# A change to a kernel

A Trainium2 kernel in Tile. Each change is traced through the code before it is run; then its result is given, and at the end why.

## The inputs

The reference program's inputs, by name, type and shape:

~~~text
x: float32 [6250, 256]
src: int32 [206250]
dst: int32 [206250]
L0_gnn_W: float32 [256, 64]
L0_gnn_Wl: float32 [4, 64]
L0_gnn_Wr: float32 [4, 64]
L0_gnn_b: float32 [64]
L0_mix_t: float32 [4]
L0_mix_w_qkv: float32 [256, 384]
L0_mix_mem_kv: float32 [2, 4, 32, 4]
L0_mix_w_out: float32 [128, 256]
L0_mix_b_out: float32 [256]
L0_mix_g_out: float32 [256]
L0_mix_g_pre: float32 [256]
L0_ffn_router_w: float32 [8, 256]
L0_ffn_w1: float32 [8, 256, 256]
L0_ffn_b1: float32 [8, 256]
L0_ffn_w2: float32 [8, 256, 256]
L0_ffn_b2: float32 [8, 256]
~~~

## The kernel

This version passes the check below. Parts that the changes do not touch are left out, as marked.

~~~python
from contextlib import ExitStack
import concourse.bass as bass
import concourse.tile as tile
from concourse import mybir
from concourse._compat import with_exitstack
from concourse.masks import make_identity
F32 = mybir.dt.float32
F16 = mybir.dt.float16
BF16 = mybir.dt.bfloat16
I32 = mybir.dt.int32
AF = mybir.ActivationFunctionType
OP = mybir.AluOpType
AX = mybir.AxisListType
PSUM = bass.MemoryType.PSUM
P = 128
GT = 4
U = 2
CB = 16
BW = 2 * CB
OWN = 4097
PB = 16
CPT = 35
CW = 36
S = 4
SN = P // S
GC = 12
CELLS = ((1, 11), (0, 11), (0, 12), (0, 12))
# ... lines 28 to 50 left out
):
    nc = tc.nc
    N, D = x.shape
    (NE,) = src.shape
    FO = gnn_W.shape[1]
    H = gnn_Wl.shape[0]
    HF = H * FO
    _, MH, DH, NM = mem_kv.shape
    HID = MH * DH
    NX, _, FF = w1.shape
    DC = D // P
    FC = FF // P
    assert D == HF == 2 * P and HID == P
    NT = -(-N // P)
    NPAD = NT * P
    last = N - (NT - 1) * P
    EC = -(-NE // P)
    e_full, e_rest = divmod(NE, P)
    NBT = -(-EC // CB)
    NST = -(-EC // BW)
    NQ = -(-NT // U)
    NB = NQ + NQ % 2
    BB = min(CB, 512 // NB)
    assert BW % BB == 0 and U == 2
    mean = NE * last / N
    CPL = min(CPT, -(-int(mean + 4 * mean ** 0.5) // P))
    TW = H + FO + 1
    VW = HF + H
    CS = CPT // S
    assert CS * S <= CPT and CS * (S - 1) - 1 + GC == CPT
    KW = 2 * HID + 1
    O_TAB = 3 * HID
    O_EL = O_TAB + H + FO
    PW = O_EL + H
    assert NPAD > N and PW <= 512 and last > 0
    groups = [(t0, min(GT, NT - t0)) for t0 in range(0, NT, GT)]
    sizes, rest = [], NT
# ... lines 88 to 93 left out
    cp = ctx.enter_context(tc.tile_pool(name="const", bufs=1))
    ident = cp.tile([P, P], F32, name="ident")
    make_identity(nc, ident)
    identb = cp.tile([P, P], BF16, name="identb")
    nc.vector.tensor_copy(identb, ident)
    iota_i = cp.tile([P, P], I32, name="iota_i")
    nc.gpsimd.iota(iota_i, pattern=[[1, P]], base=0, channel_multiplier=0)
    iota_f = cp.tile([P, P], F32, name="iota_f")
    nc.vector.tensor_copy(iota_f, iota_i)
    iota_b = cp.tile([P, P], BF16, name="iota_b")
    nc.vector.tensor_copy(iota_b, iota_i)
    iota_h = cp.tile([P, P], F16, name="iota_h")
    nc.vector.tensor_copy(iota_h, iota_i)
    piota_i = cp.tile([P, 1], I32, name="piota_i")
    nc.gpsimd.iota(piota_i, pattern=[[0, 1]], base=0, channel_multiplier=1)
    piota = cp.tile([P, 1], F32, name="piota")
    nc.vector.tensor_copy(piota, piota_i)
    ones = cp.tile([P, P], F32, name="ones")
    nc.vector.memset(ones, 1.0)
    eps_t = cp.tile([P, 1], F32, name="eps_t")
    nc.vector.memset(eps_t, 1e-5)
    stats = cp.tile([P, NT, 2], F32, name="stats")
    rstd = cp.tile([P, NT], F32, name="rstd")
    el = cp.tile([P, NT, H], F32, name="el")
    elw = cp.tile([P, NT, S, 3, H], BF16, name="elw")
    nc.gpsimd.memset(elw, 0.0)
    grid = cp.tile([P, NQ, NBT, 2, 2], F16, name="grid")
    ntot = cp.tile([NQ, NBT], F32, name="ntot")
    count = cp.tile([P, NQ, U, S], F32, name="count")
    quarter = cp.tile([P, U, S, NBT], F16, name="quarter")
    for u in range(U):
        for i in range(S):
            nc.gpsimd.memset(quarter[:, u, i], float((u + 1) * S + i))
    lack = cp.tile([P, GC, S, 2], F32, name="lack")
    for i in range(S):
        nc.gpsimd.memset(lack[:, :, i], float(P + SN * i))
    lo = cp.tile([P, U, 1 + CW], I32, name="lo")
    nc.gpsimd.memset(lo, 0)
    ones16 = cp.tile([P, P], F16, name="ones16")
    nc.vector.memset(ones16, 1.0)
    upto = cp.tile([P, P], F16, name="upto")
    nc.vector.tensor_scalar(upto, iota_f, piota, -1.0, op0=OP.is_le, op1=OP.mult)
    upto_own = cp.tile([P, P], F16, name="upto_own")
    nc.vector.tensor_scalar(upto_own, iota_f, piota, float(OWN), op0=OP.is_equal, op1=OP.mult)
    nc.vector.tensor_tensor(upto_own, upto_own, upto, op=OP.add)
    less_own = cp.tile([P, 1], F32, name="less_own")
    nc.vector.memset(less_own, -float(OWN))
    flag = cp.tile([1, 1], I32, name="flag")
    table = tc.dram_tile([NPAD, TW], F32, name="table")
    eltab = tc.dram_tile([NPAD, H], F32, name="eltab")
    base_y = tc.dram_tile([NPAD, D], F32, name="base_y")
    def load_rows(dst_tile, source, t0, n, rows):
        full = n if (t0 + n) * P <= rows else n - 1
        if full < n:
            nc.vector.memset(dst_tile[:, full, :], 0.0)
        if full:
            nc.sync.dma_start(
                out=dst_tile[:, :full, :],
                in_=source[t0 * P:(t0 + full) * P, :].rearrange("(t p) d -> p t d", p=P),
            )
        if full < n:
            r = rows - (t0 + full) * P
            nc.sync.dma_start(out=dst_tile[:r, full, :], in_=source[(t0 + full) * P:rows, :])
    def row_of(pool, source, n, name):
        t = pool.tile([P, n], F32, name=name)
        nc.scalar.dma_start(
            out=t, in_=bass.AP(tensor=source.tensor, offset=source.offset, ap=[[0, P], [1, n]])
        )
        return t
    def load_ids(pool, name, s_ap, pad):
        t_i = pool.tile([P, EC], I32, name=name)
        if e_rest:
            nc.vector.memset(t_i[:, EC - 1:EC], pad)
            nc.sync.dma_start(
                out=t_i[:e_rest, EC - 1:EC],
                in_=s_ap[e_full * P:NE].rearrange("(p o) -> p o", o=1),
            )
        nc.sync.dma_start(
            out=t_i[:, :e_full], in_=s_ap[:e_full * P].rearrange("(p c) -> p c", p=P)
        )
        return t_i
    def load_edges(pool):
        return load_ids(pool, "src_i", src, NB * U * P), load_ids(pool, "dst_i", dst, N)
    def pairs(ap):
        names = "abcd"[:len(ap.shape) - 2]
        spaced = " ".join(names)
        return ap.rearrange(f"p {spaced} (n two) -> p {spaced} n two", two=2)
    qx = ExitStack()
    qp = qx.enter_context(tc.tile_pool(name="mixq", bufs=1, side="right"))
    qw = qx.enter_context(tc.tile_pool(name="mixw", bufs=2, side="right"))
    kx = ExitStack()
    kp = kx.enter_context(tc.tile_pool(name="mixk", bufs=1, side="right"))
    mps_ctx = ExitStack()
    mps = mps_ctx.enter_context(tc.tile_pool(name="mixp", bufs=1, space=PSUM))
    sx = ExitStack()
    sp = sx.enter_context(tc.tile_pool(name="sort", bufs=1))
    sps = sx.enter_context(tc.tile_pool(name="sortp", bufs=1, space=PSUM))
    delta = sp.tile([NB, NB], F16, name="delta")
    nc.vector.tensor_scalar(delta, iota_f[:NB, :NB], piota[:NB], None, op0=OP.is_equal)
    starts = sp.tile([NB, BW // CB, CB, 2], F32, name="starts")
    nc.vector.memset(starts, 1.0)
    nc.vector.memset(starts[:, :, 0:1, 0:1], 0.0)
    one_none = sp.tile([P, 2], F16, name="one_none")
    nc.vector.memset(one_none, 0.0)
    nc.vector.memset(one_none[:, 0:1], 1.0)
    bid = sp.tile([P, EC, 2], F16, name="bid")
    va = sp.tile([P, EC, 2], F16, name="va")
    vb = sp.tile([P, EC, 2], F16, name="vb")
    with tc.tile_pool(name="ids", bufs=1) as lp:
        src_i, dst_i = load_edges(lp)
        t_i = lp.tile([P, EC], I32, name="t_i")
        t_i2 = lp.tile([P, EC], I32, name="t_i2")
        def twice(a):
            return a[:, :, None].to_broadcast([P, EC, 2])
        nc.vector.tensor_single_scalar(t_i, src_i, 8, op=OP.logical_shift_right)
        nc.vector.tensor_copy(bid, twice(t_i))
        nc.vector.tensor_single_scalar(t_i2, dst_i, 2, op=OP.logical_shift_right)
        nc.gpsimd.tensor_copy(va, twice(t_i2))
        nc.vector.tensor_scalar(
            dst_i, dst_i, 3, 9, op0=OP.bitwise_and, op1=OP.logical_shift_left
        )
        nc.vector.tensor_single_scalar(src_i, src_i, U * P - 1, op=OP.bitwise_and)
        nc.vector.scalar_tensor_tensor(
            t_i, src_i, float(P), dst_i, op0=OP.add, op1=OP.add
        )
        nc.gpsimd.tensor_copy(vb, twice(t_i))
    wcat = kp.tile([P, DC, PW], F32, name="wcat")
    nc.scalar.dma_start(out=wcat[:, :, :3 * HID], in_=w_qkv.rearrange("(c p) f -> p c f", p=P))
    nc.scalar.dma_start(
        out=wcat[:, :, O_TAB + H:O_EL], in_=gnn_W.rearrange("(c p) f -> p c f", p=P)
    )
    wlr = kp.tile([2 * H, FO], F32, name="wlr")
    nc.scalar.dma_start(out=wlr[:H, :], in_=gnn_Wr)
    nc.scalar.dma_start(out=wlr[H:, :], in_=gnn_Wl)
    gpre = kp.tile([P, DC], F32, name="gpre")
    nc.scalar.dma_start(
        out=gpre, in_=g_pre.rearrange("(c p) -> p c", p=P), allow_slow_non_contiguous=True
    )
    brow = row_of(qp, b_out, D, "brow")
    grow = row_of(qp, g_out, D, "grow")
    wo = kp.tile([P, D], F32, name="wo")
    nc.scalar.dma_start(out=wo, in_=w_out)
    mk = kp.tile([P, NM], F32, name="mk")
    nc.scalar.dma_start(out=mk, in_=mem_kv[0].rearrange("h d m -> (h d) m"))
    mv = kp.tile([P, NM], F32, name="mv")
    nc.scalar.dma_start(out=mv, in_=mem_kv[1].rearrange("h d m -> (h d) m"))
    lr_ps = mps.tile([FO, 2 * H], F32, name="tp")
    nc.tensor.transpose(lr_ps, wlr, ident[:2 * H, :2 * H])
    lrT = kp.tile([FO, 2 * H], F32, name="lrT")
    nc.scalar.copy(lrT, lr_ps)
    for c in range(DC):
        wt_ps = mps.tile([FO, P], F32, name="tp")
        nc.tensor.transpose(wt_ps, wcat[:, c, O_TAB + H:O_EL], ident)
        wT = qw.tile([FO, P], F32, name="wT")
        nc.scalar.copy(wT, wt_ps)
        wlr_ps = mps.tile([P, 2 * H], F32, name="pr")
        nc.tensor.matmul(wlr_ps, lhsT=wT, rhs=lrT, start=True, stop=True)
        nc.scalar.copy(wcat[:, c, O_TAB:O_TAB + H], wlr_ps[:, :H])
        nc.scalar.copy(wcat[:, c, O_EL:PW], wlr_ps[:, H:])
        nc.vector.tensor_scalar(
            wcat[:, c, :3 * HID], wcat[:, c, :3 * HID], gpre[:, c:c + 1], None, op0=OP.mult
        )
    q_all = qp.tile([P, NT, HID], F32, name="q_all")
    kv = kp.tile([P, NT, KW], F32, name="kv")
    nc.gpsimd.memset(kv[:, :, KW - 1:KW], 1.0)
    kmax = kp.tile([P, HID], F32, name="kmax")
    def xn_of():
        return qw.tile([P, D], F32, name="xn")
    def project(t0, n):
        xt = qw.tile([P, GT, D], F32, name="xt")
        load_rows(xt, x, t0, n, N)
        root = float(D) ** -0.5
        for j in range(n):
            nc.scalar.activation(
                xn_of(), xt[:, j, :], AF.Copy, scale=1.0 / D, accum_out=stats[:, t0 + j, 0:1]
            )
        mroot = qw.tile([P, GT], F32, name="mroot")
        nc.scalar.activation(mroot[:, :n], stats[:, t0:t0 + n, 0], AF.Copy, scale=-root)
        for j in range(n):
            nc.scalar.activation(
                xn_of(), xt[:, j, :], AF.Square, scale=root, bias=mroot[:, j:j + 1],
                accum_out=stats[:, t0 + j, 1:2],
            )
        var = stats[:, t0:t0 + n, 1]
        rs = rstd[:, t0:t0 + n]
        nc.scalar.activation(rs, var, AF.Sqrt, bias=eps_t)
        nc.vector.reciprocal(rs, rs)
        rn = qw.tile([P, GT], F32, name="rn")
        nc.scalar.activation(rn[:, :n], var, AF.Sqrt, scale=float(D))
        nc.vector.tensor_mul(rn[:, :n], rn[:, :n], rs)
        nc.vector.tensor_scalar_max(rn[:, :n], rn[:, :n], 1e-12)
        nc.vector.reciprocal(rn[:, :n], rn[:, :n])
        nc.vector.tensor_scalar_mul(rn[:, :n], rn[:, :n], float(D) ** 0.5)
        shift = qw.tile([P, GT], F32, name="shift")
# ... lines 288 to 290 left out
        tab = qw.tile([P, GT, TW - 1 + H], F32, name="tab")
        for j in range(n):
# ... lines 293 to 297 left out
            xT_ps = mps.tile([P, DC, P], F32, name="tp")
            for c in range(DC):
                nc.tensor.transpose(xT_ps[:, c, :], xn[:, c * P:(c + 1) * P], ident)
            xT = qw.tile([P, DC, P], F32, name="xT")
            nc.scalar.copy(xT, xT_ps)
            pr = mps.tile([P, PW], F32, name="pr")
# ... lines 304 to 311 left out
            nc.scalar.copy(tab[:, j, :], pr[:, O_TAB:PW])
        nc.gpsimd.tensor_copy(el[:, t0:t0 + n, :], tab[:, :n, TW - 1:])
        nc.gpsimd.memset(tab[:, :n, TW - 1:TW], 1.0)
        nc.sync.dma_start(
            out=table[t0 * P:(t0 + n) * P, :].rearrange("(t p) f -> p t f", p=P),
# ... lines 317 to 319 left out
    sw = sw_ctx.enter_context(tc.tile_pool(name="sortw", bufs=2))
    def flat(t):
        return t.rearrange("p a b -> p (a b)")
    def sort_batch(t):
# ... lines 324 to 326 left out
        ends = [min(w, a + CB) for a in range(0, w, CB)]
        nb = len(ends)
        bs = slice(t * (BW // CB), t * (BW // CB) + nb)
        def two(a, n):
            return a[:, :, None, :].to_broadcast([a.shape[0], w, n, 2])
        def row(a, n):
            return pairs(a)[:, None].to_broadcast([a.shape[0], w, n, 2])
        ob = sw.tile([P, BW, NB], F16, name="ob")
# ... lines 335 to 338 left out
        n_ps = sps.tile([NB, BW, 2], F32, name="n_ps")
# ... lines 340 to 343 left out
        inc = sw.tile([NB, BW, 2], F16, name="inc")
        nc.vector.tensor_tensor_scan(
            flat(inc[:, :w]), starts.rearrange("q b c two -> q (b c two)")[:, :2 * w],
            flat(n_ps[:, :w]), 0.0, op0=OP.mult, op1=OP.add,
        )
        if w == BW:
# ... lines 350 to 356 left out
        ahead = sw.tile([NB, BW, NB], F16, name="ahead", bufs=1)
# ... lines 358 to 360 left out
        r_ps = sps.tile([P, BW // BB, 512], F32, name="r_ps")
        for i, a in enumerate(range(0, w, BB)):
            z = min(w, a + BB)
            part = r_ps[:, i, :(z - a) * NB]
            nc.tensor.matmul(part, lhsT=upto_own, rhs=flat(ob[:, a:z]), start=True, stop=False)
            nc.tensor.matmul(
                part, lhsT=ones16[:NB, :], rhs=flat(ahead[:, a:z]), start=False, stop=True
            )
        rank = sw.tile([P, BW], F32, name="rank")
# ... lines 370 to 382 left out
        rank2 = sw.tile([P, BW, 2], F16, name="rank2")
# ... lines 384 to 386 left out
        rv = sw.tile([P, BW, 2, NB], F16, name="rv")
# ... lines 388 to 391 left out
        ohp = sw.tile([P, BW, P], F16, name="ohp")
# ... lines 393 to 395 left out
        g_ps = sps.tile([P, BW // CB, 2, NB], F32, name="g_ps")
# ... lines 397 to 409 left out
    def context():
# ... lines 411 to 414 left out
        km_ps = mps.tile([HID, P], F32, name="tp")
        nc.tensor.transpose(km_ps, kmax, ident)
        kcol = kp.tile([P, 2], F32, name="kcol")
        nc.vector.tensor_reduce(kcol[:, 0:1], km_ps, axis=AX.X, op=OP.max)
        nc.vector.tensor_reduce(kcol[:, 1:2], mk, axis=AX.X, op=OP.max)
        kmc = kp.tile([P, 1], F32, name="kmc")
        nc.vector.tensor_max(kmc, kcol[:, 0:1], kcol[:, 1:2])
        kr_ps = mps.tile([P, HID], F32, name="tp")
        nc.tensor.transpose(kr_ps, kmc.to_broadcast([P, P]), ident)
        krow = kp.tile([P, HID], F32, name="krow")
        nc.vector.tensor_copy(krow, kr_ps)
        nkm = kp.tile([P, 1], F32, name="nkm")
        nc.vector.tensor_scalar_mul(nkm, kmc, -1.0)
        emk = kp.tile([P, NM], F32, name="emk")
        nc.scalar.activation(emk, mk, AF.Exp, bias=nkm)
        mm_ps = mps.tile([NM, 2, P], F32, name="tp")
        nc.tensor.transpose(mm_ps[:, 0, :], emk, ident)
        nc.tensor.transpose(mm_ps[:, 1, :], mv, ident)
        memT = kp.tile([NM, 2, P + 1], F32, name="memT")
        nc.vector.memset(memT, 1.0)
        nc.vector.tensor_copy(memT[:, :, :P], mm_ps)
        ctx_ps = mps.tile([P, HID + 1], F32, name="pr")
        nc.tensor.matmul(ctx_ps, lhsT=memT[:, 0, :P], rhs=memT[:, 1, :], start=True, stop=False)
        yield
        for t0, n in groups:
            kk = kv[:, t0:t0 + n, :HID]
            nc.gpsimd.tensor_sub(kk, kk, krow[:, None, :].to_broadcast([P, n, HID]))
            nc.scalar.activation(kk, kk, AF.Exp)
            for t in range(t0, t0 + n):
                rows = P if t < NT - 1 else last
                nc.tensor.matmul(
                    ctx_ps, lhsT=kv[:rows, t, :HID], rhs=kv[:rows, t, HID:KW],
                    start=False, stop=(t == NT - 1),
                )
            yield
        rden = kp.tile([P, 1], F32, name="rden")
        nc.vector.reciprocal(rden, ctx_ps[:, HID:HID + 1])
        nc.vector.tensor_scalar_mul(rden, rden, float(DH) ** -0.5)
        cbd = kp.tile([P, HID], F32, name="cbd")
# ... lines 454 to 457 left out
        cT_ps = mps.tile([P, HID], F32, name="tp")
        nc.tensor.transpose(cT_ps, cbd, ident)
        cT = kp.tile([P, HID], F32, name="cT")
        nc.scalar.copy(cT, cT_ps)
        cw_ps = mps.tile([P, D], F32, name="pr")
# ... lines 463 to 465 left out
    cw = qp.tile([P, D], F32, name="cw")
# ... lines 467 to 472 left out
    elp = kp.tile([P, NT, 3, H], BF16, name="elp")
    rest = kp.tile([P, NT, H], F32, name="rest")
    nc.vector.tensor_copy(elp[:, :, 0, :], el)
    nc.vector.tensor_tensor(rest, el, elp[:, :, 0, :], op=OP.subtract)
    nc.vector.tensor_copy(elp[:, :, 1, :], rest)
    nc.vector.tensor_tensor(rest, rest, elp[:, :, 1, :], op=OP.subtract)
    nc.vector.tensor_copy(elp[:, :, 2, :], rest)
    for i in range(S):
# ... lines 481 to 489 left out
    over = cp.tile([NQ, 1], F32, name="over")
    nc.vector.tensor_reduce(over, ntot, axis=AX.X, op=OP.max)
    nc.vector.tensor_single_scalar(over, over, float(P), op=OP.is_gt)
    f_ps = sps.tile([1, 1], F32, name="n_ps")
    nc.tensor.matmul(f_ps, lhsT=over, rhs=ones[:NQ, 0:1], start=True, stop=True)
    flag_f = cp.tile([1, 2], F32, name="flag_f")
# ... lines 496 to 498 left out
    mps_ctx.close()
    gate = []
    def later(ins):
        tc.add_manual_dep(
            ins.ins, gate[0].ins.name,
            mybir.DependencyInfo(mybir.DependencyClass.NoSync, mybir.DependencyReason.DATA),
        )
    def attention():
        up = qp.tile([P, NT], F32, name="up")
        nc.vector.tensor_scalar_add(up, rstd, 1.0)
        mr = qp.tile([P, NT], F32, name="mr")
        nc.vector.tensor_mul(mr, stats[:, :, 0], rstd)
        for t0, n in groups:
            q_g = q_all[:, t0:t0 + n, :]
            qq = q_g.rearrange("p t (h d) -> p t h d", h=MH)
            qm = qw.tile([P, GT, MH], F32, name="qm")
            later(nc.vector.tensor_reduce(qm[:, :n], qq, axis=AX.X, op=OP.max))
            nc.vector.tensor_sub(qq, qq, qm[:, :n, :, None].to_broadcast([P, n, MH, DH]))
            nc.scalar.activation(q_g, q_g, AF.Exp)
            nc.vector.tensor_reduce(qm[:, :n], qq, axis=AX.X, op=OP.add)
            nc.vector.reciprocal(qm[:, :n], qm[:, :n])
            nc.vector.tensor_mul(qq, qq, qm[:, :n, :, None].to_broadcast([P, n, MH, DH]))
            yield
            o_g = qw.tile([P, GT, D], F32, name="o_g")
            ss = qw.tile([P, GT], F32, name="ss")
            for j in range(n):
                qT_ps = yps.tile([P, P], F32, name="y_ps")
                nc.tensor.transpose(qT_ps, q_all[:, t0 + j, :], ident)
                qT = qw.tile([P, P], F32, name="qT")
                nc.scalar.copy(qT, qT_ps)
                o_ps = yps.tile([P, D], F32, name="y_ps")
                nc.tensor.matmul(o_ps, lhsT=qT, rhs=cw, start=True, stop=True)
                nc.vector.tensor_add(o_g[:, j, :], o_ps, brow)
                sq = qw.tile([P, D], F32, name="sq")
# ... lines 533 to 538 left out
            xt = qw.tile([P, GT, D], F32, name="xt")
            load_rows(xt, x, t0, n, N)
            for j in range(n):
                t = t0 + j
                later(nc.vector.tensor_scalar(
                    xt[:, j, :], xt[:, j, :], up[:, t:t + 1], mr[:, t:t + 1],
                    op0=OP.mult, op1=OP.subtract,
                ))
                nc.vector.scalar_tensor_tensor(
# ... lines 548 to 556 left out
    W = {}
    def open_experts():
        fp = fx.enter_context(tc.tile_pool(name="ffn", bufs=1, side="right"))
        w1s = fp.tile([P, NX, DC, FF], F32, name="w1s")
        w2s = fp.tile([P, NX, FC, D], F32, name="w2s")
        b1r = fp.tile([NX * FC, P], F32, name="b1r")
        nc.sync.dma_start(out=b1r, in_=b1.rearrange("e (c p) -> (e c) p", p=P))
        rws = fp.tile([NX, D], F32, name="rws")
        nc.sync.dma_start(out=rws, in_=router_w)
        b2s = fp.tile([NX, D], F32, name="b2s")
# ... lines 567 to 571 left out
        desc = fp.tile([P, NX], F32, name="desc")
        nc.vector.tensor_scalar(desc, iota_f[:, :NX], -1.0, float(NX), op0=OP.mult, op1=OP.add)
        b1s = fp.tile([P, NX * FC], F32, name="b1s")
        rwT = fp.tile([P, DC, NX], F32, name="rwT")
        b1_ps = yps.tile([P, NX * FC], F32, name="y_ps")
        nc.tensor.transpose(b1_ps, b1r, ident[:NX * FC, :NX * FC])
        nc.vector.tensor_copy(b1s, b1_ps)
        for c in range(DC):
            rw_ps = yps.tile([P, NX], F32, name="y_ps")
# ... lines 581 to 584 left out
        W["fw"] = fx.enter_context(tc.tile_pool(name="ffnw", bufs=1, side="right"))
    results = []
    def finish_steps(hps, yps, x2, t0, n, rows_left, gb, more=None):
# ... lines 588 to 592 left out
        def rows_at(t, k):
            return slice(t * P, (t + k) * P) if isinstance(t, int) else bass.ds(t * P, k * P)
        def front():
            yt = fw.tile([P, GT, D], F32, name="yt")
# ... lines 597 to 603 left out
            em = fw.tile([P, GT, D], F32, name="em")
            nc.vector.tensor_scalar_min(em[:, :n, :], xg, 0.0)
            nc.scalar.activation(em[:, :n, :], em[:, :n, :], AF.Exp)
            nc.vector.scalar_tensor_tensor(
                em[:, :n, :], em[:, :n, :], -1.0, yt[:, :n, :], op0=OP.add, op1=OP.add
            )
            nc.vector.scalar_tensor_tensor(xg, xg, 0.0, em[:, :n, :], op0=OP.max, op1=OP.add)
            mv2 = fw.tile([P, GT, 2], F32, name="mv2")
            for j in range(n):
                bn = fw.tile([P, 6], F32, name="bn2", bufs=4)
                nc.vector.bn_stats(bn, x2[:, j, :])
                nc.vector.bn_aggr(mv2[:, j, :], bn)
            rs2 = fw.tile([P, GT], F32, name="rs2")
            nc.scalar.activation(rs2[:, :n], mv2[:, :n, 1], AF.Sqrt, bias=eps_t)
            nc.vector.reciprocal(rs2[:, :n], rs2[:, :n])
            tokT = fw.tile([P, DC, GT * P], F32, name="tokT")
            lg = fw.tile([P, GT, NX], F32, name="lg")
            for j in range(n):
                tok = fw.tile([P, D], F32, name="tok", bufs=2)
                nc.vector.tensor_scalar(
                    tok, x2[:, j, :], mv2[:, j, 0:1], rs2[:, j:j + 1],
                    op0=OP.subtract, op1=OP.mult,
                )
                tk_ps = yps.tile([P, DC, P], F32, name="y_ps")
# ... lines 628 to 631 left out
                lg_ps = yps.tile([P, NX], F32, name="y_ps")
# ... lines 633 to 639 left out
        def route():
            lg = held["lg"][:, :n, :]
            def small(name, shape):
                return fw.tile([P, GT, *shape], F32, name=name)[:, :n]
            def bc(a):
                return a[:, :, None].to_broadcast([P, n, NX])
# ... lines 646 to 651 left out
            nc.scalar.activation(pr_e, pr_e, AF.Exp)
            nc.vector.tensor_reduce(psum_e, pr_e, axis=AX.X, op=OP.add)
            nc.vector.reciprocal(psum_e, psum_e)
            nc.vector.tensor_mul(pr_e, pr_e, bc(psum_e))
            def pick(oh, mx_v):
                nc.vector.tensor_tensor(oh, lg, bc(mx_v), op=OP.is_equal)
                nc.vector.tensor_mul(oh, oh, desc_b)
                nc.vector.tensor_reduce(pos, oh, axis=AX.X, op=OP.max)
                nc.vector.tensor_tensor(oh, desc_b, bc(pos), op=OP.is_equal)
            pick(oh1, m1)
            nc.vector.scalar_tensor_tensor(lg, oh1, -3.0e38, lg, op0=OP.mult, op1=OP.add)
            nc.vector.tensor_reduce(m2, lg, axis=AX.X, op=OP.max)
            pick(oh2, m2)
            nc.vector.tensor_add(oh1, oh1, oh2)
            nc.vector.tensor_mul(oh1, oh1, pr_e)
            nc.vector.tensor_reduce(psum_e, oh1, axis=AX.X, op=OP.add)
            nc.vector.tensor_scalar_max(psum_e, psum_e, 1e-12)
            nc.vector.reciprocal(psum_e, psum_e)
            comb = small("comb", (NX,))
            nc.vector.tensor_mul(comb, oh1, bc(psum_e))
            for j in range(n):
                cT_p = yps.tile([NX, P], F32, name="y_ps")
                nc.tensor.transpose(cT_p, comb[:, j, :], ident)
                cTs = fw.tile([NX, P], F32, name="cTs", bufs=2)
                nc.scalar.copy(cTs, cT_p)
                yb = yps.tile([P, D], F32, name="y_ps")
# ... lines 678 to 680 left out
        def hidden(e, f):
            if f == 0:
                held[e] = fw.tile([P, FC, GT * P], F32, name="hT", bufs=2)
            if more is not None and f % 2:
                h_ps = more.tile([P, P], F32, name="s_ps")
            else:
                h_ps = hps.tile([P, GT * P], F32, name="h_ps")
# ... lines 688 to 699 left out
        def result(e, js):
            for j in js:
                y_ps = yps.tile([P, D], F32, name="y_ps")
                for f in range(FC):
                    nc.tensor.matmul(
                        y_ps, lhsT=held[e][:, f, j * P:(j + 1) * P], rhs=w2s[:, e, f, :],
                        start=(f == 0), stop=(f == FC - 1),
                    )
                results.append(nc.vector.scalar_tensor_tensor(
                    x2[:, j, :], y_ps, held["comb"][:, j, e:e + 1], x2[:, j, :],
                    op0=OP.mult, op1=OP.add,
                ))
        def store():
            full = n if rows_left is None else n - 1
            if full:
                nc.sync.dma_start(
                    out=out[rows_at(t0, full), :].rearrange("(t p) d -> p t d", p=P),
                    in_=x2[:, :full, :],
                )
            if full < n:
                nc.sync.dma_start(out=out[(NT - 1) * P:N, :], in_=x2[:rows_left, n - 1, :])
# ... lines 721 to 733 left out
    def heads(x2_j, sums, weights):
        ri = held_pool[0].tile([P, H], F32, name="ri")
        nc.vector.tensor_scalar_max(ri, weights, 1e-12)
        nc.vector.reciprocal(ri, ri)
        nc.vector.tensor_tensor(
            x2_j.rearrange("p (h f) -> p h f", h=H), sums,
            ri[:, :, None].to_broadcast([P, H, FO]), op=OP.mult,
        )
    held_pool = []
    gx = ExitStack()
    gw = gx.enter_context(tc.tile_pool(name="edgew", bufs=2))
    held_pool.append(gw)
    pl = gx.enter_context(tc.tile_pool(name="pl", bufs=1, space=PSUM))
    pt = gx.enter_context(tc.tile_pool(name="pt", bufs=1, space=PSUM))
    pe = gx.enter_context(tc.tile_pool(name="pe", bufs=1, space=PSUM))
    pa = gx.enter_context(tc.tile_pool(name="pa", bufs=1, space=PSUM))
    hps = gx.enter_context(tc.tile_pool(name="hp", bufs=1, space=PSUM))
    yps = gx.enter_context(tc.tile_pool(name="yp", bufs=2, space=PSUM))
    none = gw.tile([1, (1 + CPT) * 3 * H], BF16, name="none", bufs=1)
    nc.vector.memset(none, 0.0)
    pv = gx.enter_context(tc.tile_pool(name="pv", bufs=1, space=PSUM))
    bank = pv.tile([P, 512], F32, name="bank")
# ... lines 756 to 765 left out
    iota_p, iota_q = iota_p.bitcast(F16), iota_q.bitcast(BF16)
    W["gb_s"] = gb_s
    def twos(ap, n):
        return ap[:, :, None, :].to_broadcast([P, ap.shape[1], n, 2])
    def pack(q):
        ub = gw.tile([P, NBT], I32, name="ub", bufs=1)
        nc.vector.tensor_copy(ub, grid[:, q, :, 1, 0])
        nc.vector.tensor_scalar(
            ub, ub, 511, 5, op0=OP.bitwise_and, op1=OP.logical_shift_right
        )
        uh = gw.tile([P, NBT], F16, name="uh", bufs=1)
        nc.vector.tensor_copy(uh, ub)
        inc = gw.tile([P, U, S, NBT], F32, name="inc", bufs=1)
        for u in range(U):
            ohs = gw.tile([P, S, NBT], F16, name="ohs")
            nc.vector.tensor_tensor(
                ohs, uh[:, None, :].to_broadcast([P, S, NBT]), quarter[:, u], op=OP.is_equal
            )
            here = pl.tile([P, S, NBT], F32, name="s_ps")
            nc.tensor.matmul(flat(here), lhsT=upto, rhs=flat(ohs), start=True, stop=True)
            total = pt.tile([P, S, NBT], F32, name="t_ps")
            nc.tensor.matmul(flat(total), lhsT=ones16, rhs=flat(ohs), start=True, stop=True)
            nc.vector.tensor_tensor_scan(
                flat(inc[:, u]), ones[:, 0:1].to_broadcast([P, S * NBT]), flat(total),
                float(u * CW * P), op0=OP.mult, op1=OP.add,
            )
            nc.vector.tensor_copy(count[:, q, u], inc[:, u, :, NBT - 1])
            nc.vector.tensor_tensor(inc[:, u], inc[:, u], here, op=OP.add)
            nc.vector.tensor_tensor(inc[:, u], inc[:, u], ohs, op=OP.mult)
        half = S // 2
        nc.vector.tensor_tensor(
            inc[:, :, :half], inc[:, :, :half], inc[:, :, half:], op=OP.add
        )
        nc.vector.tensor_tensor(inc[:, 0, :half], inc[:, 0, :half], inc[:, 1, :half], op=OP.add)
        to_i = gw.tile([P, 2, NBT], I32, name="to_i", bufs=1)
        nc.vector.tensor_tensor(to_i[:, 1], inc[:, 0, 0], inc[:, 0, 1], op=OP.add)
        nc.vector.tensor_single_scalar(to_i[:, 0], to_i[:, 1], 7, op=OP.logical_shift_right)
        nc.vector.tensor_single_scalar(to_i[:, 1], to_i[:, 1], P - 1, op=OP.bitwise_and)
        to = gw.tile([P, 2, NBT, 2], F16, name="to")
        for i in range(2):
            nc.scalar.copy(to[:, i], to_i[:, i, :, None].to_broadcast([P, NBT, 2]))
        nc.vector.tensor_copy(
            edges, grid[:, q].rearrange("p t i two -> p (t i two)").bitcast(F32)
        )
        edges_q = edges.bitcast(F16).rearrange("p (t i two) -> p t i two", i=2, two=2)
        iota_2 = pairs(iota_p)[:, None]
        s_ps = pl.tile([P, 2, U * CW], F32, name="s_ps")
        for t0 in range(0, NBT, PB):
            m = min(PB, NBT - t0)
            ohc = gw.tile([P, PB, U * CW], F16, name="ohc")
            nc.vector.tensor_tensor(
                pairs(ohc[:, :m]), twos(to[:, 0, t0:t0 + m], U * CW // 2),
                iota_2[:, :, :U * CW // 2].to_broadcast([P, m, U * CW // 2, 2]),
                op=OP.is_equal,
            )
            rc = gw.tile([P, PB, 2, U * CW], F16, name="rc")
            for i in range(2):
                nc.vector.tensor_tensor(
                    pairs(rc[:, :m, i, :]), pairs(ohc[:, :m]),
                    twos(edges_q[:, t0:t0 + m, i, :], U * CW // 2), op=OP.mult,
                )
            ohp = gw.tile([P, PB, P], F16, name="ohp")
            nc.vector.tensor_tensor(
                pairs(ohp[:, :m]), twos(to[:, 1, t0:t0 + m], P // 2),
                iota_2.to_broadcast([P, m, P // 2, 2]), op=OP.is_equal,
            )
            for t in range(t0, t0 + m):
                nc.tensor.matmul(
                    flat(s_ps), lhsT=ohp[:, t - t0, :], rhs=flat(rc[:, t - t0]),
                    start=(t == 0), stop=(t == NBT - 1),
                )
        s_i = gw.tile([P, 2, U * CW], I32, name="s_i", bufs=1)
        nc.vector.tensor_copy(flat(s_i), flat(s_ps))
        hi = gw.tile([P, U * CW], I32, name="hi", bufs=1)
        nc.vector.tensor_single_scalar(hi, s_i[:, 1], 9, op=OP.logical_shift_right)
        dst_x = gw.tile([P, U * CW], I32, name="dst_x", bufs=3)
        nc.vector.scalar_tensor_tensor(dst_x, s_i[:, 0], 4.0, hi, op0=OP.mult, op1=OP.add)
        gate.append(nc.vector.tensor_scalar_min(dst_x, dst_x, NPAD - 1))
        nc.vector.tensor_single_scalar(
            lo[:, :, 1:], s_i[:, 1].rearrange("p (u c) -> p u c", u=U), 511, op=OP.bitwise_and
        )
        for u in range(min(U, NT - q * U)):
            loc = gw.tile([P, GC, S, 2], BF16, name="loc", bufs=5)
            for i in range(S):
                nc.vector.scalar_tensor_tensor(
                    loc[:, :, i], lo[:, u, i * CS:i * CS + GC, None].to_broadcast([P, GC, 2]),
                    float(-u * P), lack[:, :, i], op0=OP.add, op1=OP.subtract,
                )
            ready[q * U + u] = (gather(dst_x[:, u * CW:], columns(q * U + u)), loc)
    def columns(b):
        return CPT if b < NT - 1 else CPL
    def gather(dst_x, n):
        xe = gw.tile([P, CPT, TW], F32, name="xe", bufs=3)
        for c in range(n):
            nc.gpsimd.indirect_dma_start(
                out=xe[:, c, :],
                out_offset=None,
                in_=table,
                in_offset=bass.IndirectOffsetOnAxis(ap=dst_x[:, c:c + 1], axis=0),
            )
        return xe
    def look(b, k):
        if k == 0:
            oh = gw.tile([P, GC, S, SN], BF16, name="oh", bufs=3)
            nc.vector.tensor_tensor(
                pairs(oh.rearrange("p g s n -> p (g s) n")),
                pairs(iota_q)[:, None].to_broadcast([P, GC * S, SN // 2, 2]),
                twos(ready[b][1].rearrange("p g s two -> p (g s) two"), SN // 2),
                op=OP.is_equal,
            )
            seen[b] = oh, pe.tile([P, 1 + CPT, 3, H], F32, name="e_ps")
        elif k < 3:
            oh, e_ps = seen[b]
            gh = GC // 2
            g0 = (k - 1) * gh
            t_ps = pt.tile([P, gh, P], BF16, name="t_ps")
            for g in range(gh):
                nc.tensor.transpose(
                    t_ps[:, g, :], oh[:, g0 + g].rearrange("p s n -> p (s n)"), identb
                )
            ohT = gw.tile([P, gh, P], BF16, name="ohT")
            nc.scalar.copy(ohT, t_ps)
            if k == 1:
                nc.tensor.matmul(
                    e_ps.rearrange("p c i h -> p (c i h)"), lhsT=identb[0:1, :], rhs=none,
                    start=True, stop=False,
                )
            for g in range(gh):
                nc.tensor.matmul(
                    e_ps[:, g0 + g::CS][:, :S].rearrange("p s i h -> p s (i h)"),
                    lhsT=ohT[:, g, :],
                    rhs=elw[:, b].rearrange("p s i h -> p s (i h)"),
                    start=False, stop=(g0 + g == GC - 1),
                )
    def weights(xe, e_ps, n, behind):
        z = gw.tile([P, CPT, H], F32, name="z")[:, :n]
        nc.vector.tensor_reduce(
            z, e_ps[:, 1:1 + n].rearrange("p c i h -> p c h i"), axis=AX.X, op=OP.add
        )
        ins = nc.vector.tensor_add(z, z, xe[:, :n, :H])
        tc.keep_in_program_order(ins)
        for other in behind:
            tc.add_manual_dep(
                ins.ins, other.ins.name,
                mybir.DependencyInfo(mybir.DependencyClass.NoSync, mybir.DependencyReason.DATA),
            )
        nc.vector.scalar_tensor_tensor(z, z, 0.2, z, op0=OP.mult, op1=OP.max)
        ew = gw.tile([P, CPT, H], F32, name="ew")[:, :n]
        nc.scalar.activation(ew, z, AF.Exp)
        nc.vector.tensor_copy(ew_s[:, :n], ew)
    def sums(i, oh, xe, a_ps, end):
        g0, g1 = CELLS[i]
        g1 = min(g1, end - i * CS + 1)
        n = g1 - g0
        c0 = i * CS - 1 + g0
        ohw = gw.tile([P, GC, H, SN], F32, name="ohw")
        nc.vector.tensor_tensor(
            ohw[:, :n],
            oh[:, g0:g1, i, None, :].to_broadcast([P, n, H, SN]),
            ew_s[:, c0:c0 + n, :, None].to_broadcast([P, n, H, SN]),
            op=OP.mult,
        )
        for c in range(c0, c0 + n):
            nc.tensor.matmul(
                a_ps[:, i].rearrange("f h n -> f (h n)"),
                lhsT=xe[:, c, H:],
                rhs=ohw[:, c - c0].rearrange("p h n -> p (h n)"),
                start=(c == c0), stop=(c == c0 + n - 1),
            )
    todo = [[attention(), 3 * len(groups)]]
    def some_more(calls=None):
        steps = 1 if calls is None else -(-sum(max(1, n) for _, n in todo) // calls)
        while todo and steps:
            try:
                next(todo[0][0])
                todo[0][1] -= 1
                steps -= 1
            except StopIteration:
                todo.pop(0)
                if "fw" not in W:
                    qx.close()
                    open_experts()
    ready = {}
    seen = {}
    pack(0)
    for k in range(S):
        look(0, k)
    pack(1)
    for t0, n in blocks:
        x2 = gw.tile([P, GT, D], F32, name="x2", bufs=3)
        for j in range(n):
            b = t0 + j
            xe, _ = ready.pop(b)
            oh, e_ps = seen.pop(b)
            if n < GT:
                some_more(n - j)
            weights(xe, e_ps, columns(b), results[-GT:] if n == 1 else [])
            a_ps = pa.tile([FO + 1, S, H, SN], F32, name="a_ps")
            for k in range(S):
                sums(k, oh, xe, a_ps, columns(b))
                if b + 1 < NT:
                    look(b + 1, k)
                if k == 1 and b % U == U - 1 and b + U + 1 < NT:
                    pack(b // U + 2)
                if n == GT:
                    some_more()
            a_s = gw.tile([FO + 1, H, S, SN], F32, name="a_s")
            nc.scalar.copy(a_s.rearrange("f h s n -> f s h n"), a_ps)
            hd_ps = yps.tile([P, H, FO + 1], F32, name="y_ps")
            for h in range(H):
                nc.tensor.transpose(
                    hd_ps[:, h, :], a_s[:, h].rearrange("f s n -> f (s n)"),
                    ident[:FO + 1, :FO + 1],
                )
            heads(x2[:, j, :], hd_ps[:, :, :FO], hd_ps[:, :, FO])
        rows_left = None if (t0 + n) * P <= N else last
        more = pl if n == 1 else None
        todo.append([finish_steps(hps, yps, x2, t0, n, rows_left, gb_s, more), NX + 3])
    seen_n = count[0:1].rearrange("p q u s -> p (q u) s")[:, :NT]
    away = cp.tile([1, NT, S], F32, name="away")
    away2 = cp.tile([1, NT, S], F32, name="away2")
    nc.vector.memset(away2, 0.0)
    for i in range(S):
        most = P * (i * CS - 1 + CELLS[i][1])
        for u in range(U):
            at = float(u * CW * P)
            n_u = seen_n[:, u::U, i]
            nc.vector.tensor_single_scalar(away[:, u::U, i], n_u, at + most, op=OP.is_gt)
            if i < S - 1:
                least = P * ((i + 1) * CS - 1)
                nc.vector.tensor_single_scalar(away2[:, u::U, i], n_u, at + least, op=OP.is_lt)
    most = float((NT - 1) % U * CW * P + CPL * P)
    nc.vector.tensor_single_scalar(
        away[:, NT - 1:, S - 1], seen_n[:, NT - 1:, S - 1], most, op=OP.is_gt
    )
    nc.vector.tensor_tensor(away, away, away2, op=OP.add)
    nc.vector.tensor_reduce(
        flag_f[:, 1:2], away.rearrange("p b s -> p (b s)"), axis=AX.X, op=OP.max
    )
    nc.vector.tensor_tensor(flag, flag_f[:, 0:1], flag_f[:, 1:2], op=OP.add)
    while todo:
        some_more()
    gx.close()
    over_n = nc.values_load(
        flag[0:1, 0:1], min_val=0, max_val=2 * P,
        skip_runtime_bounds_check_because="a count of node tiles",
    )
    with tc.If(over_n > 0):
        with ExitStack() as gx:
            ap_ = gx.enter_context(tc.tile_pool(name="accp", bufs=1))
            gw = gx.enter_context(tc.tile_pool(name="allw", bufs=2))
            held_pool[0] = gw
            acc = ap_.tile([P, NT * VW], F32, name="acc")
            nc.vector.memset(acc, 0.0)
            src_i, dst_i = load_edges(ap_)
            src_f = ap_.tile([P, EC], F32, name="src_f")
            nc.vector.tensor_copy(src_f, src_i)
            nc.vector.tensor_scalar_min(src_i, src_i, NPAD - 1)
            with tc.tile_pool(name="allp", bufs=4, space=PSUM) as aps:
                with tc.For_i(0, EC, 1) as c:
                    ix = gw.tile([P, 2], I32, name="ix")
                    nc.vector.tensor_copy(ix[:, 0:1], src_i[:, bass.ds(c, 1)])
                    nc.vector.tensor_copy(ix[:, 1:2], dst_i[:, bass.ds(c, 1)])
                    s_f = gw.tile([P, 1], F32, name="s_f")
                    nc.vector.tensor_copy(s_f, src_f[:, bass.ds(c, 1)])
                    le = gw.tile([P, H], F32, name="le")
                    xe = gw.tile([P, TW], F32, name="xe1")
                    for t_x, tab_x, i in ((le, eltab, 0), (xe, table, 1)):
                        nc.gpsimd.indirect_dma_start(
                            out=t_x,
                            out_offset=None,
                            in_=tab_x,
                            in_offset=bass.IndirectOffsetOnAxis(ap=ix[:, i:i + 1], axis=0),
                        )
                    z = gw.tile([P, H], F32, name="z1")
                    nc.vector.tensor_add(z, le, xe[:, :H])
                    nc.vector.scalar_tensor_tensor(z, z, 0.2, z, op0=OP.mult, op1=OP.max)
                    v = gw.tile([P, VW], F32, name="v1")
                    nc.scalar.activation(v[:, HF:VW], z, AF.Exp)
                    nc.vector.tensor_tensor(
                        v[:, :HF].rearrange("p (h f) -> p h f", h=H),
                        xe[:, None, H:H + FO].to_broadcast([P, H, FO]),
                        v[:, HF:VW, None].to_broadcast([P, H, FO]),
                        op=OP.mult,
                    )
                    for t in range(NT):
                        oh = gw.tile([P, P], F32, name="oh1")
                        nc.vector.tensor_scalar(
                            oh, iota_f, float(t * P), s_f, op0=OP.add, op1=OP.is_equal
                        )
                        a1 = aps.tile([P, VW], F32, name="a1")
                        nc.tensor.matmul(a1, lhsT=oh, rhs=v, start=True, stop=True)
                        a_t = acc[:, t * VW:(t + 1) * VW]
                        nc.vector.tensor_add(a_t, a_t, a1)
            with tc.tile_pool(name="allf", bufs=2) as fw, tc.tile_pool(
                name="hp2", bufs=2, space=PSUM
            ) as hp2, tc.tile_pool(name="yp2", bufs=2, space=PSUM) as yp2:
                def finish(t0, n, rows_left):
                    x2 = fw.tile([P, GT, D], F32, name="x2")
                    for j in range(n):
                        cols = (
                            slice((t0 + j) * VW, (t0 + j + 1) * VW)
                            if isinstance(t0, int)
                            else bass.ds((t0 + j) * VW, VW)
                        )
                        sums = fw.tile([P, VW], F32, name="sums")
                        nc.vector.tensor_copy(sums, acc[:, cols])
                        heads(
                            x2[:, j, :], sums[:, :HF].rearrange("p (h f) -> p h f", h=H),
                            sums[:, HF:VW],
                        )
                    for _ in finish_steps(hp2, yp2, x2, t0, n, rows_left, W["gbrow"]):
                        pass
                n_full = (N // P) // GT * GT
                with tc.For_i(0, n_full, GT) as t0:
                    finish(t0, GT, None)
                for t0 in range(n_full, NT, GT):
                    n = min(GT, NT - t0)
                    finish(t0, n, None if (t0 + n) * P <= N else last)
    fx.close()
_INS = [
    "x", "src", "dst", "L0_gnn_W", "L0_gnn_Wl", "L0_gnn_Wr", "L0_gnn_b", "L0_mix_w_qkv",
    "L0_mix_mem_kv", "L0_mix_w_out", "L0_mix_b_out", "L0_mix_g_out", "L0_mix_g_pre",
    "L0_ffn_router_w", "L0_ffn_w1", "L0_ffn_b1", "L0_ffn_w2", "L0_ffn_b2",
]
def kernel(**inputs):
# ... lines 1092 to 1095 left out
    from concourse.bass_utils import run_bass_kernel_spmd as _run
    nc = _bacc.Bacc("TRN2", target_bir_lowering=False, num_devices=1)
    arrays, args = {}, []
    for name in _INS:
        a = _np.ascontiguousarray(inputs[name])
        arrays[f"in_{name}_dram"] = a
        args.append(
            nc.dram_tensor(
# ... lines 1104 to 1107 left out
    args.append(
        nc.dram_tensor(
            "out_0_dram", shape, _mybir.dt.from_np(_np.dtype("float32")), kind="ExternalOutput"
        ).ap()
    )
    with _tile.TileContext(nc) as tc:
        tile_gps_layer(tc, *args)
    r = _run(nc, [arrays], core_ids=[0])
    return r.results[0]["out_0_dram"]
~~~

## The check

Each version is built for the chip and then run in the instruction-level simulator with its race detector on. The run must end, and the outputs must be finite and agree with the reference within bounds. A version can fail by a data race, a semaphore race, a deadlock, NaN or inf, wrong values, a read of memory that it has not written, or a refusal by the build. The simulator fills memory that was never written with NaN and refuses most reads of bytes that still belong to an earlier tile. Tile gives a tile its slot at its first write; tiles of one tag take their slots in the order in which the code first writes them, while other ready work may be reordered; a deadlock over slots is found when the kernel is built.

## Change 1, to the kernel above

~~~diff
--- before.py
+++ after.py
@@ -207,6 +207,7 @@
             return a[:, :, None].to_broadcast([P, EC, 2])
         nc.vector.tensor_single_scalar(t_i, src_i, 8, op=OP.logical_shift_right)
         nc.vector.tensor_copy(bid, twice(t_i))
+        nc.vector.tensor_single_scalar(dst_i, dst_i, 1, op=OP.add)
         nc.vector.tensor_single_scalar(t_i2, dst_i, 2, op=OP.logical_shift_right)
         nc.gpsimd.tensor_copy(va, twice(t_i2))
         nc.vector.tensor_scalar(
@@ -840,7 +841,7 @@
         nc.vector.tensor_single_scalar(hi, s_i[:, 1], 9, op=OP.logical_shift_right)
         dst_x = gw.tile([P, U * CW], I32, name="dst_x", bufs=3)
         nc.vector.scalar_tensor_tensor(dst_x, s_i[:, 0], 4.0, hi, op0=OP.mult, op1=OP.add)
-        gate.append(nc.vector.tensor_scalar_min(dst_x, dst_x, NPAD - 1))
+        gate.append(nc.vector.tensor_single_scalar(dst_x, dst_x, 1, op=OP.subtract))
         nc.vector.tensor_single_scalar(
             lo[:, :, 1:], s_i[:, 1].rearrange("p (u c) -> p u c", u=U), 511, op=OP.bitwise_and
         )
@@ -854,14 +855,20 @@
             ready[q * U + u] = (gather(dst_x[:, u * CW:], columns(q * U + u)), loc)
     def columns(b):
         return CPT if b < NT - 1 else CPL
+    gathered = []
     def gather(dst_x, n):
         xe = gw.tile([P, CPT, TW], F32, name="xe", bufs=3)
+        if len(gathered) < 3:
+            nc.gpsimd.memset(xe, 0.0)
+            gathered.append(xe)
         for c in range(n):
             nc.gpsimd.indirect_dma_start(
                 out=xe[:, c, :],
                 out_offset=None,
                 in_=table,
                 in_offset=bass.IndirectOffsetOnAxis(ap=dst_x[:, c:c + 1], axis=0),
+                bounds_check=NPAD - 1,
+                oob_is_err=False,
             )
         return xe
     def look(b, k):
~~~

### Trace

1. Hunks in order.
 - `load_edges` block: `dst_i` gains 1 in place before the split into `va` (upper bits) and `vb` (lower two bits and the local source).
 - `pack`: the clamp of `dst_x` to `NPAD - 1` becomes a subtraction of 1, and `gate` holds that instruction.
 - `gather`: a Python list `gathered`. The first three `xe` tiles (tag `xe`, `bufs=3`) get a GpSimd memset of zero, and every indirect DMA gets `bounds_check=NPAD - 1, oob_is_err=False`.

2. Does the +1 survive the encoding? A real edge gives `t_i2 = (dst+1) >> 2`, and `dst_i` becomes `((dst+1) & 3) << 9`. The lower code adds a source of 0..255 plus 128, so the largest `vb` is 1536 + 383 = 1919, exact in F16. `va` moves up by at most one. For pad edges, `dst` is N and becomes N+1, but their source `NB * U * P` gives bucket NB, outside the buckets. The add reads the loaded `dst_i` and precedes both of its users on the same tile, so Tile orders it. This closes.

3. Decode: `hi = s_i[:, 1] >> 9` is 0..3, and `dst_x = 4*s_i[:, 0] + hi` is dst+1. After the new subtraction a real cell holds dst, at most N-1, below NPAD. All values are far below 2^24, where VectorE's FP32 arithmetic is exact on integers. Real cells gather the same rows as before.

4. What does an empty cell hold? `s_ps` is a sum of one-hot products starting with `start=(t == 0)`, so a cell with no edge is 0. Formerly `dst_x` was 0 and row 0 of `table` was fetched, writing the cell. Now `dst_x` is 0 - 1 = -1. With `oob_is_err=False` an index outside the bound is meant to be skipped without an error, so that partition of `xe[:, c, :]` gets no data. The Trainium skill does not say how a negative index is treated; the +1/-1 pair has a use only if it is skipped.

5. Are there empty cells among those read? `pack` numbers the edges of node tile u from `u * CW * P`, and `gather` covers `CPT` = 35 columns, 4480 cells. `CPT` leaves slack and a node tile's edge count varies, so an exact fill of every tile on the ordinary path is not to be expected. Some tail cells, and any gaps between quarters, are empty.

6. First trips: `pack(0)` calls `gather` for b = 0 and 1, `pack(1)` for 2 and 3. For b = 0, 1, 2, `len(gathered)` is 0, 1, 2, so the memset writes the whole `[P, CPT, TW]` tile. GpSimd may write SBUF, and Tile orders the memset before the DMAs into the same tile. Empty cells there read 0.0.

7. Fourth trip, b = 3: `len(gathered)` is 3, no memset. `xe` is a new tile in one of the three slots, released after `sums` of an earlier tile. Its only writers are the indirect DMAs, whose -1 partitions transfer nothing. Those bytes still hold rows of the earlier tile. A middle trip, say b = 10, and the last, with `CPL` columns, are the same.

8. Who reads those bytes? `weights` runs `nc.vector.tensor_add(z, z, xe[:, :n, :H])` over all 128 partitions and n columns. `sums` uses `lhsT=xe[:, c, H:]`, again all partitions. No line confines either read to written cells.

9. Would the numbers be wrong if the read were let through? An empty cell has `lo` = 0, and `loc` subtracts at least 128, so a negative value would not match a local node index; the definition of `iota_q` is left out. The one-hot is then zero and stale finite rows are multiplied by zero. So arithmetic alone gives no wrong value, and the three memsets keep NaN out of the first users of each slot.

10. Does harmless arithmetic satisfy the check? The check refuses most reads of bytes that still belong to an earlier tile. Harmless weights come after that read. Only an accounting that marks a DMA's whole output as written, skipped partitions included, would let it pass.

11. Remaining places: the removed clamp guarded oversized sums in overflow; the bound now skips them. The overflow branch loads its own `src_i` and `dst_i`, without the +1. `gate[0].ins` still names a VectorE instruction.

12. Forecast: the fault met first is the read in `weights` for b = 3, where cells skipped by index -1 still hold an earlier `xe` tile's bytes. It does not depend on the schedule. The remaining doubt is how a skipped partition is accounted.

Verdict before the run: it reads memory that it has not written, or goes out of bounds (chance of passing: 23 in 100).

### Result

The version passed the check. It also gave the right result on a Trainium2 chip.

## Why change 1 passed

A near version produced NaN or inf:

~~~text
NonfiniteError: xe_6605 has 716 nan elements, 3.995535714285714%
~~~

From that version to this one:

~~~diff
--- before.py
+++ after.py
@@ -856,6 +856,10 @@
     def columns(b):
         return CPT if b < NT - 1 else CPL
+    gathered = []
     def gather(dst_x, n):
         xe = gw.tile([P, CPT, TW], F32, name="xe", bufs=3)
+        if len(gathered) < 3:
+            nc.gpsimd.memset(xe, 0.0)
+            gathered.append(xe)
         for c in range(n):
             nc.gpsimd.indirect_dma_start(
@@ -1014,5 +1018,5 @@
         skip_runtime_bounds_check_because="a count of node tiles",
     )
-    with tc.If(over_n > 100000):
+    with tc.If(over_n > 0):
         with ExitStack() as gx:
             ap_ = gx.enter_context(tc.tile_pool(name="accp", bufs=1))
~~~

The easiest place to break is an empty cell. There `s_ps` is 0, `dst_x` becomes -1, and with `oob_is_err=False` the indirect DMA leaves that partition of `xe[:, c, :]` unwritten. The near version shows this: `xe_6605 has 716 nan elements, 3.995535714285714%` means 716 of 17920. That is 128 × 35 × 4, the size of `xe[:, :n, :H]` in `weights` with n = `CPT` and H = 4 (inferred from the count), so 179 of 4480 cells were skipped. The tile was likely in a slot never filled before, since unwritten memory is NaN.

`if len(gathered) < 3:` with `nc.gpsimd.memset(xe, 0.0)` fills the first three tiles, one per slot of `bufs=3`. The other hunk only changes when the overflow branch runs; that branch gathers into a different tile, `xe1`. Later tiles inherit zeros or old gathered rows, all finite. An empty cell has `lo` = 0 and `loc` at most -128, so by intent `oh` is zero there (the lines defining `iota_q` are left out), and `ohw` multiplies a finite `ew_s` by zero. The skipped cell adds nothing.

No ownership refusal arose for reused slots. Likely the DMA's whole output range counts as the new tile's; this rule is inferred from the result. In the kernel before the change, index 0 fetched row 0, so every partition was written.

The trace in hindsight. Step 10 went wrong. It read "a read of bytes that still belong to an earlier tile" as covering partitions that a skipped index leaves alone, and step 12 made that its forecast, with the accounting as its remaining doubt; the run refuted the forecast. It never tested whether the checker accounts by data actually landed or by the output that the DMA names. `out=xe[:, c, :]` names all 128 partitions of each of the n columns that `weights` and `sums` then read, so by the operand no read byte of b = 3 lacks a write under the new tile. Step 10 itself stated that this accounting would let the version pass, but the verdict bet against it without grounds.

Exactly three memsets for `bufs=3` are also what a guard against NaN per slot looks like; a per-tile ownership rule that accounts by data actually landed would have needed one for every tile. Steps 4 to 7 and 9 hold: the near run confirms that -1 is skipped and empty cells exist, and step 9 gave the right reason that stale rows do no harm.

To carry over. When an indirect DMA is made to skip out-of-range indices, check that each slot of the destination tag is filled with finite data before its first gather, and that skipped rows reach the result only through a zero weight. Old rows in a reused slot are then harmless, and in this run they were not refused.
